# A change to a kernel

A Trainium2 kernel in Tile. Each change is traced through the code before it is run; then its result is given, and at the end why.

## The inputs

The reference program's inputs, by name, type and shape:

~~~text
L0_attn_x: float32 [2, 1024, 512]
L0_attn_ln_gamma: float32 [512]
L0_attn_ln_beta: float32 [512]
L0_attn_W_in: float32 [512, 8]
L0_attn_b_in: float32 [8]
L0_attn_decay_logit: float32 [8]
L0_attn_W_out: float32 [8, 512]
L0_attn_b_out: float32 [512]
L0_attn_D_skip: float32 [512]
L0_attn_W_down: float32 [512, 8]
L0_attn_b_down: float32 [8]
L0_attn_W_up: float32 [8, 512]
L0_attn_b_up: float32 [512]
L0_ffn_W1: float32 [2048, 512]
L0_ffn_W2: float32 [512, 2048]
L0_ffn_W3: float32 [2048, 512]
L1_attn_W_qkv: float32 [1536, 512]
L1_attn_b_qkv: float32 [1536]
L1_attn_W_out: float32 [512, 512]
L1_attn_b_out: float32 [512]
L1_ffn_w_gate: float32 [512, 2048]
L1_ffn_w_up: float32 [512, 2048]
L1_ffn_w_down: float32 [2048, 512]
~~~

## The kernel

This version passes the check below. Parts that the changes do not touch are left out, as marked.

~~~python
import math
from contextlib import ExitStack
import concourse.bass as bass
import concourse.tile as tile
from concourse import mybir
from concourse.masks import make_identity
from concourse._compat import with_exitstack
F32 = mybir.dt.float32
BF16 = mybir.dt.bfloat16
AF = mybir.ActivationFunctionType
ALU = mybir.AluOpType
PSUM = bass.MemoryType.PSUM
P = 128
B, S, D = 2, 1024, 512
N = B * S
TT = 512
NTT = N // TT
NJ = TT // P
KC = D // P
HID = 2048
G = 4
GW = HID // G
NC = HID // P
R = 8
NH, HD = 16, 32
HG = NH * HD // P
QT = S // P
EPS = 1e-5
MASKED = -1e30
@with_exitstack
def two_layers(ctx: ExitStack, tc: tile.TileContext, t: dict, out: bass.AP):
    nc = tc.nc
    cst = ctx.enter_context(tc.tile_pool(name="cst", bufs=1))
# ... lines 34 to 39 stand in the diff
    def ps_wide(name):
        nonlocal wides
        wides += 1
        return ps_pair(name, wides % 3)
    def ps_bank(name, which):
        return ps.tile([P, 512], F32, tag=f"bank{which}", name=name)
    def ps_tr(name):
        return ps_wide(name)[:, 0, :].rearrange("p (k c) -> p k c", c=P)
    x1 = {}
    def load_x(i):
        x1[i] = res.tile([P, NJ, D], F32, tag=f"x1_{i}", name=f"x1_{i}")
# ... lines 51 to 56 stand in the diff
    bqk = cst.tile([P, 2 * HG], F32, name="bqk")
    bo = cst.tile([P, D], F32, name="bo_bc")
    mhalf = cst.tile([P, 4], F32, name="mhalf")
    nc.gpsimd.memset(mhalf, -0.5)
    def rstd(dst, var, name):
        n = var.shape[1]
        ve = sm.tile([P, 4], F32, tag="ve", name=f"ve_{name}")
        nc.vector.tensor_scalar_add(ve[:, :n], var, EPS)
        nc.gpsimd.tensor_tensor(dst, ve[:, :n], mhalf[:, :n], ALU.pow)
    def statistics(mv, rs, src, n, name):
        st = sm.tile([P, 4, 6], F32, tag="st", name=f"st_{name}")
        for j in range(n):
# ... lines 69 to 84 stand in the diff
            nc.tensor.transpose(pt[:, k, :], src[:, k * P : (k + 1) * P], ident)
        d = dst[:, :, j * P : (j + 1) * P]
        if act:
            nc.scalar.copy(d, pt)
        else:
            nc.vector.tensor_copy(d, pt)
    def combine_x(pool, x, y, name):
# ... lines 92 to 102 stand in the diff
        ]
        nc.gpsimd.tensor_add(s[0], w2[:, :, :2, :], w2[:, :, 2:, :])
        nc.gpsimd.tensor_sub(s[1], s[0], w1[:, :, :2, :])
        nc.gpsimd.tensor_sub(s[2], w1[:, :, :2, :], w2[:, :, :2, :])
        nc.gpsimd.tensor_sub(s[3], w1[:, :, 2:, :], s[1])
        return s
    def products(pair, a, x, start=False, stop=False):
        for m in range(2):
            for k in range(2):
                nc.tensor.matmul(
# ... lines 113 to 155 stand in the diff
        wqk[hg] = res.tile([P, KC, 2, P], F32, tag="wqk", name=f"wqk_{hg}", bufs=2)
        for m in range(2):
            nc.sync.dma_start(
                out=wqk[hg][:, :, m, :],
                in_=t["WqkvT"][:, m * D + hg * P : m * D + (hg + 1) * P].rearrange(
# ... lines 161 to 163 left out
    with tc.tile_pool(name="a", bufs=1) as a:
        NU = NC // 2
        w13 = {}
        def load_w13(m):
            pool, tag, bufs = (res, "wqk", 2) if m % 5 in (2, 3) else (a, "w13", 3)
# ... lines 169 to 180 stand in the diff
        for q in range(4):
# ... lines 182 to 200 stand in the diff
            return [ps_bank(f"{name}_{n}", n) for n in range(2)]
        turn = 0
        def one_bank(name):
            nonlocal turn
            turn += 1
            return ps_bank(name, turn % 2)
        had = ident
        step = 1
        while step < P:
            nxt = a.tile([P, P], F32, tag="had", name=f"had{step}", bufs=2)
            v0 = had.rearrange("p (n two h) -> p n two h", two=2, h=step)
            v1 = nxt.rearrange("p (n two h) -> p n two h", two=2, h=step)
            nc.gpsimd.tensor_add(v1[:, :, 0, :], v0[:, :, 0, :], v0[:, :, 1, :])
# ... lines 214 to 244 stand in the diff
        )
# ... lines 246 to 256 stand in the diff
            nc.gpsimd.tensor_copy(b_wide, bcol.unsqueeze(2).to_broadcast([P, KC, P]))
            ones = a.tile([P, P], F32, name="ones_a")
            nc.gpsimd.memset(ones, 1.0)
            pw, pc = two_banks("prep")
            for k in range(KC):
                nc.tensor.transpose(
                    pw[:, k * P : (k + 1) * P], wo_aug[:, k * P : (k + 1) * P], ident
# ... lines 264 to 270 left out
            for k in range(KC):
                nc.tensor.matmul(
                    pc[:, 2 * R : 3 * R], ones, wa[:, k, :], start=(k == 0), stop=(k == KC - 1)
                )
            for k in range(KC):
                nc.tensor.matmul(
                    pc[:, 3 * R : 4 * R], wo_t[:, k, :], wa[:, k, :],
                    start=(k == 0), stop=(k == KC - 1),
                )
# ... lines 280 to 303 stand in the diff
        def to_rank(i, n):
            pu = one_bank(f"pu_{n}_{i}")
            for j in range(NJ):
                nc.tensor.transpose(pu[:, j * P : (j + 1) * P], by_rank[:, j, :], ident)
            sb = row(f"u_{i}") if n == 0 else a.tile(
                [P, TT], F32, tag="rank", name=f"rank_{i}", bufs=2
# ... lines 310 to 314 left out
        def branch_in(i):
            pp = one_bank(f"pp_{i}").rearrange("p (j e) -> p j e", e=P)
            for j in range(NJ):
                for k in range(KC):
                    nc.tensor.matmul(
                        pp[:, j, : 3 * R], xt0[i][:, k, j * P : (j + 1) * P], wp[:, k, :],
                        start=(k == 0), stop=(k == KC - 1),
                    )
            low[i] = sm.tile([P, NJ, 3 * R], F32, tag="low", name=f"low_{i}")
            nc.scalar.copy(low[i], pp[:, :, : 3 * R])
        def branch_scan(i):
            v = by_rank.rearrange("p j (r e) -> p j r e", e=32)
            for j in range(NJ):
                nc.vector.scalar_tensor_tensor(
                    v[:, j, :, :R], spread(low[i][:, j, :R]), s2[i][:, j : j + 1],
                    spread(c_io[:, :R]), ALU.mult, ALU.add,
                )
            u = to_rank(i, 0)
            ht[i] = a.tile([P, TT], F32, tag="ht", name=f"ht_{i}", bufs=2)
            first = (i * TT) % S == 0
            nc.vector.tensor_tensor_scan(
# ... lines 336 to 394 stand in the diff
            up = i in hf_t and (i, half) not in joined
            if up:
                joined.add((i, half))
            banks = two_banks(f"acc_{n}_{i}_{half}")
            for bank, j in zip(banks, js):
# ... lines 400 to 404 left out
            if up:
                for bank, j in zip(banks, js):
                    rows = slice(32 * j, 32 * j + R + 1)
# ... lines 408 to 411 left out
            for bank, j in zip(banks, js):
                r = x1[i][:, j, :]
                nc.vector.tensor_add(r, r, bank)
        joined = set()
        def some_downs(n):
            for _ in range(min(n, len(downs))):
                down(*downs.pop(0))
# ... lines 419 to 469 stand in the diff
                if m < 4 * NU:
                    load_w13(m)
# ... lines 472 to 477 stand in the diff
            (0, m): b.tile([P, S], F32, tag=f"qk{m}", name=f"qk{m}_0", bufs=3) for m in range(2)
        }
        vals = {(0, 0, 0): b.tile([P, D], F32, tag="v", name="v_0_0_0", bufs=12)}
        wv = b.tile([P, KC, D], F32, tag="wvo", name="wv")
        nc.sync.dma_start(
            out=wv, in_=t["WqkvT"][:, 2 * D :].rearrange("(k p) c -> p k c", p=P)
# ... lines 484 to 489 left out
        nc.gpsimd.affine_select(
            out=mask, in_=mask, compare_op=ALU.is_ge, fill=MASKED,
            base=0, pattern=[[-1, P]], channel_multiplier=1,
        )
        identb = b.tile([P, P], BF16, name="identb")
        nc.vector.tensor_copy(identb, ident)
        onesb = b.tile([P, P], BF16, name="onesb")
        nc.gpsimd.memset(onesb, 1.0)
        ones = b.tile([P, HD], F32, name="ones")
        nc.gpsimd.memset(ones, 1.0)
        parts3 = [b.tile([P, QT, 4, HD], BF16, name=f"parts_{i}") for i in range(2)]
# ... lines 501 to 516 stand in the diff
        def piece(name, lhs, rhs, done):
            got = []
            def part(n):
                if n == 0:
                    got.append(ps_bank(name, 1))
# ... lines 522 to 541 left out
        def values(bb, n, j):
            def done(pv):
                if (bb, n, j) not in vals:
                    vals[bb, n, j] = b.tile(
                        [P, D], F32, tag="v", name=f"v_{bb}_{n}_{j}", bufs=12
                    )
                nc.vector.tensor_add(vals[bb, n, j], pv, bv)
            return piece(
                f"pv_{bb}_{n}_{j}", lambda k: xt1[2 * bb + n][:, k, j * P : (j + 1) * P],
                lambda k: wv[:, k, :], done,
            )
        tops, negs = {}, {}
        def maxima(u, qt, c):
            q, k = qk[u, 0], qk[u, 1]
            if qt == 0:
                tops[u] = sm.tile([P, 2, QT, 4], F32, tag="tops", name=f"tops_{u}", bufs=2)
            e = min((qt + 1) * P - c * 512, 512)
            pair = [ps_wide(f"m_{u}_{qt}_{c}_{p}") for p in range(2)]
            for h in range(4):
                rows = slice(h * HD, (h + 1) * HD)
                nc.tensor.matmul(
                    pair[h // 2][:, h % 2, :e], q[rows, qt * P : (qt + 1) * P],
                    k[rows, c * 512 : c * 512 + e], start=True, stop=True,
                )
            for p in range(2):
                if c == qt // 4:
                    d = pair[p][:, :, e - P : e]
                    nc.vector.tensor_add(d, d, mask.unsqueeze(1).to_broadcast([P, 2, P]))
                nc.vector.tensor_reduce(
# ... lines 571 to 601 stand in the diff
            pair = [ps_wide(f"s_{name}_{p}") for p in range(2)]
            for h in range(4):
                rows = slice(h * HD, (h + 1) * HD)
                nc.tensor.matmul(
                    pair[h // 2][:, h % 2, s:], k[rows, kt * P : (kt + 1) * P], q[rows, cols],
                    start=True, stop=False,
                )
# ... lines 609 to 615 stand in the diff
            for p in range(2):
                if kt == 0:
                    pt = b.tile([P, 2, 512], F32, tag=f"acc{p}", name=f"acc_{name}_{p}", bufs=2)
                else:
                    pt = b.tile([P, 2, 512], F32, tag="pt", name=f"pt_{name}_{p}", bufs=5)
# ... lines 621 to 631 left out
        held, sums = {}, {}
        def gather(u, j, kt, s, pts):
            bb, hg = units[u]
# ... lines 635 to 638 left out
            last = kt == 4 * j + 3
            v = vals[bb, kt // NJ, kt % NJ][:, hg * P : (hg + 1) * P]
            for h in range(4):
                rows = slice(h * HD, (h + 1) * HD)
                nc.tensor.matmul(
                    po[rows, s:], v[:, rows], pts[h // 2][:, h % 2, s:],
# ... lines 645 to 658 stand in the diff
                    pw[rows, :], ones, sums[u, j][h // 2][:, h % 2, :],
                    start=True, stop=True, tile_position=(0, h * HD),
                )
            inv[u, j] = b.tile([P, 512], F32, tag="inv", name=f"inv_{u}_{j}", bufs=1)
            nc.scalar.copy(inv[u, j], pw)
        def divide(u, j, q):
# ... lines 665 to 672 left out
        def project_out(m):
# ... lines 674 to 676 left out
            return piece(
                f"po_{m}",
                lambda k: att[m // QT * HG + k, m // NJ % 2][:, m % NJ * P : (m % NJ + 1) * P],
                lambda k: wout[:, k, :], done,
            )
        first = [
            (u, qt, c) for u in range(len(units)) for qt in range(QT) for c in range(qt // 4 + 1)
        ]
# ... lines 685 to 696 stand in the diff
                    rest.append((lo, per * u - ahead - 1, project(u, x // 2, x % 2)))
# ... lines 698 to 711 stand in the diff
        def load_first_gu(m):
            w = first_gu[0, m] = res.tile([P, 2, KC, P], F32, tag="wqk", name=f"gu_0_{m}", bufs=2)
            nc.sync.dma_start(out=w, in_=t["gu"][m])
# ... lines 715 to 729 stand in the diff
                ready = [x for x in rest if x[0] <= n]
                if not ready:
                    return False
                x = min(ready, key=lambda x: x[1])
                rest.remove(x)
# ... lines 735 to 745 stand in the diff
                > last - n
                for last in {x[1] for x in rest}
            )
        for x in range(4):
# ... lines 750 to 775 stand in the diff
                f(*args)
    with tc.tile_pool(name="c", bufs=1, reuse_waits="tile") as c_:
        units = [(pb, g, half) for pb in range(2) for g in range(G) for half in range(2)]
        gu_w = dict(first_gu)
        def load_gu(n, m):
            pb, g, half = units[n]
# ... lines 782 to 794 left out
            hi = c_.tile([P, 2, TT], F32, tag="hi", name=f"hi_{name}")
            lo = c_.tile([P, 2, TT], F32, tag="lo", name=f"lo_{name}")
            first = c_.tile([P, 4, TT], BF16, tag="first", name=f"first_{name}")
# ... lines 798 to 826 left out
        tt = None
# ... lines 828 to 834 left out
        def some_downs(n):
            for _ in range(min(n, len(downs))):
                down(*downs.pop(0))
        for n, (pb, g, half) in enumerate(units):
# ... lines 839 to 845 stand in the diff
                load_down(0)
            if half == 0:
                h = [
                    c_.tile([P, 4, TT], F32, tag="h", name=f"h_{n}_{m}", bufs=4) for m in range(2)
                ]
            def hook(at):
                if at < 3 or half == 0 and at > 4:
# ... lines 853 to 860 stand in the diff
                load_gu(n + 2, 0)
                load_gu(n + 2, 1)
            if half == 0 and n + 2 < len(units):
                load_down(n // 2 + 1)
            if half == 1:
                for m, i in enumerate((i0, i1)):
# ... lines 867 to 883 left out
    def at_groups(rows, fill=0.0):
# ... lines 885 to 890 left out
    row = np.ones((R + 2, D), np.float32)
# ... lines 892 to 901 left out
        "decay": at_groups(v["L0_attn_decay_logit"].reshape(R, 1), -1e4),
# ... lines 903 to 907 left out
        "Wo_by": at_groups(row),
# ... lines 909 to 934 left out
~~~

## The check

Each version is built for the chip and then run in the instruction-level simulator with its race detector on. The run must end, and the outputs must be finite and agree with the reference within bounds. A version can fail by a data race, a semaphore race, a deadlock, NaN or inf, wrong values, a read of memory that it has not written, or a refusal by the build. The simulator fills memory that was never written with NaN and refuses most reads of bytes that still belong to an earlier tile. Tile gives a tile its slot at its first write; tiles of one tag take their slots in the order in which the code first writes them, while other ready work may be reordered; a deadlock over slots is found when the kernel is built.

## Change 1, to the kernel above

~~~diff
--- before.py
+++ after.py
@@ -34,6 +34,22 @@
     res = ctx.enter_context(tc.tile_pool(name="res", bufs=1))
     sm = ctx.enter_context(tc.tile_pool(name="sm", bufs=3))
     ps = ctx.enter_context(tc.tile_pool(name="ps", bufs=1, space=PSUM))
+    def mark():
+        return len(nc.cur_bb.bb.instructions)
+    def in_program_order(start):
+        engines = [e.engine for e in (nc.tensor, nc.vector, nc.scalar, nc.gpsimd)]
+        last = {}
+        for ins in nc.cur_bb.bb.instructions[start:]:
+            if ins.engine in engines:
+                if ins.engine in last:
+                    tc.add_manual_dep(
+                        ins, last[ins.engine],
+                        mybir.DependencyInfo(
+                            mybir.DependencyClass.NoSync, mybir.DependencyReason.DATA
+                        ),
+                        reason="program order",
+                    )
+                last[ins.engine] = ins.name
     wides = 0
     def ps_pair(name, which):
         return ps.tile([P, 2, 512], F32, tag=f"wide{which}", name=name)
@@ -51,6 +67,7 @@
         for j in range(NJ):
             r = i * TT + j * P
             nc.sync.dma_start(out=x1[i][:, j, :], in_=t["x"][r : r + P, :])
+    start0 = mark()
     load_x(0)
     ident = cst.tile([P, P], F32, name="ident")
     make_identity(nc, ident)
@@ -69,16 +86,12 @@
             nc.vector.bn_stats(st[:, j, :], src[:, j, :])
             nc.vector.bn_aggr(mv[:, j, :], st[:, j, :])
         rstd(rs, mv[:, :, 1], name)
-    def scaled(dst, src, mv, rs, j):
-        nc.vector.tensor_scalar(
-            dst, src, mv[:, j, 0:1], rs[:, j : j + 1], ALU.subtract, ALU.mult
+    def offsets(nm, mv, rs):
+        nc.vector.scalar_tensor_tensor(nm, mv[:, :, 0], -1.0, rs, ALU.mult, ALU.mult)
+    def scaled(dst, src, nm, rs, j):
+        nc.scalar.activation(
+            dst, src, AF.Identity, scale=rs[:, j : j + 1], bias=nm[:, j : j + 1]
         )
-    def normalize(dst, src, n, name):
-        mv = sm.tile([P, 4, 2], F32, tag="mv", name=f"mv_{name}")
-        rs = sm.tile([P, 4], F32, tag="rs", name=f"rs_{name}")
-        statistics(mv[:, :n], rs[:, :n], src, n, name)
-        for j in range(n):
-            scaled(dst[:, j, :], src[:, j, :], mv, rs, j)
     def transpose_row(dst, src, j, bank, act):
         pt = bank.rearrange("p (k c) -> p k c", c=P)
         for k in range(KC):
@@ -92,11 +105,14 @@
         tt = [
             pool.tile([P, 2, TT], F32, tag=f"t{n}", name=f"t{n}_{name}") for n in (1, 2, 4)
         ]
-        nc.vector.tensor_sub(tt[0], y[:, :2, :], x[:, :2, :])
-        nc.vector.tensor_sub(tt[1], y[:, 2:, :], tt[0])
-        nc.vector.tensor_sub(y[:, :2, :], y[:, 2:, :], y[:, :2, :])
-        nc.vector.tensor_sub(tt[2], x[:, 2:, :], tt[1])
-        return tt[0], tt[1], y[:, :2, :], tt[2]
+        tt.insert(2, y[:, :2, :])
+        def first():
+            nc.vector.tensor_sub(tt[0], y[:, :2, :], x[:, :2, :])
+            nc.vector.tensor_sub(tt[1], y[:, 2:, :], tt[0])
+        def second():
+            nc.vector.tensor_sub(tt[2], y[:, 2:, :], y[:, :2, :])
+            nc.vector.tensor_sub(tt[3], x[:, 2:, :], tt[1])
+        return tt, first, second
     def combine_w(pool, w1, w2, name):
         s = [
             pool.tile([P, 2, 2, P], F32, tag=f"s{m}", name=f"s{m}_{name}") for m in range(1, 5)
@@ -113,43 +129,47 @@
                     pair[:, m, :], a[:, m, k, :], x[:, k, :],
                     start=start and k == 0, stop=stop and k == 1, skip_group_check=True,
                 )
-    def activate(h, e, pair):
-        nc.vector.tensor_add(e, e, pair)
-        nc.scalar.activation(h, e[:, 0, :], AF.Silu)
-        nc.vector.tensor_mul(h, h, e[:, 1, :])
-    def gate_up(pool, name, w1, w2, x, y, tt, h, hook, first=False):
-        s = combine_w(pool, w1, w2, name)
+    def gate_up(pool, name, w1, w2, s, x, y, tt, h, hook, order="", first=None):
         e = [pool.tile([P, 2, TT], F32, tag=f"e{m}", name=f"e{m}_{name}") for m in range(1, 4)]
         pa, pb, pc = (ps_pair(f"p{m}_{name}", m) for m in range(3))
-        def second():
+        def gate(h, e, pair):
+            nc.vector.tensor_add(e, e, pair)
+            nc.scalar.activation(h, e[:, 0, :], AF.Silu)
+        def up(h, e):
+            nc.vector.tensor_mul(h, h, e[:, 1, :])
+        def other_half():
             products(pb, w1[:, :, 2:, :], x[:, 2:, :], start=True, stop=True)
-            activate(h(0, 0), e[0], pb)
+            gate(h(0, 0), e[0], pb)
             hook(3)
+            up(h(0, 0), e[0])
         products(pa, w1[:, :, :2, :], x[:, :2, :], start=True)
         nc.scalar.copy(e[0], pa)
         hook(0)
-        if first:
-            second()
-            tt = tt()
+        if order == "early":
+            other_half()
+            y, tt = first()
         products(pc, s[0], tt[0], start=True)
         hook(1)
         products(pa, s[1], tt[1])
         nc.scalar.copy(e[1], pa)
         hook(2)
-        if not first:
-            second()
+        if not order:
+            other_half()
         products(pa, s[2], tt[2])
         nc.scalar.copy(e[2], pa)
+        gate(h(1, 1), e[2], pc)
+        if order == "late":
+            other_half()
         hook(4)
-        activate(h(1, 1), e[2], pc)
+        up(h(1, 1), e[2])
         products(pc, s[3], y[:, 2:, :], stop=True)
-        activate(h(0, 1), e[1], pc)
+        gate(h(0, 1), e[1], pc)
         hook(5)
+        up(h(0, 1), e[1])
         products(pa, w2[:, :, 2:, :], tt[3], stop=True)
         nc.scalar.activation(h(1, 0), pa[:, 0, :], AF.Silu)
         nc.vector.tensor_mul(h(1, 0), h(1, 0), pa[:, 1, :])
         hook(6)
-        return tt
     xt0, xt1 = {}, {}
     wqk = {}
     def load_qk(hg):
@@ -169,12 +189,15 @@
             w13[m] = pool.tile([P, 2, KC, P], F32, tag=tag, name=f"w13_{m}", bufs=bufs)
             nc.sync.dma_start(out=w13[m], in_=t["W13"][m % NC])
         w2h = a.tile([P, 4, NC, P], F32, name="w2h")
-        def const(name, shape, bc=False):
+        def const(name, shape, bc=False, queue=nc.sync):
             sb = a.tile(shape, F32, name=f"{name}_sb")
-            nc.sync.dma_start(out=sb, in_=t[name].partition_broadcast(P) if bc else t[name])
+            queue.dma_start(out=sb, in_=t[name].partition_broadcast(P) if bc else t[name])
             return sb
-        gcol, bcol, dcol = (const(n, [P, KC]) for n in ("gcol", "bcol", "dcol"))
-        w_io = const("W_io", [P, KC, 2 * R])
+        gcol, dcol, w_io, dlogit = (
+            const(n, shape, queue=nc.scalar) for n, shape in (
+                ("gcol", [P, KC]), ("dcol", [P, KC]), ("W_io", [P, KC, 2 * R]), ("decay", [P, 1])
+            )
+        )
         load_w13(0)
         load_x(1)
         load_w13(1)
@@ -182,19 +205,19 @@
             nc.sync.dma_start(out=w2h[:, q], in_=t["W2q"][q])
             if q < 3:
                 load_w13(q + 2)
+        bcol = const("bcol", [P, KC])
         b_io = const("b_io", [P, 2 * R], True)
-        dlogit = const("decay", [P, 1])
         gd = const("gamma", [P, D], True)
         wo_aug, wup_aug = const("Wo_aug", [P, D]), const("Wup_aug", [P, D])
         def row(name):
             return a.tile([P, D], F32, tag="row", name=name, bufs=3)
+        factors = {}
         for name in ("dskip", "Wo_by"):
-            tmp = row(f"{name}_tmp")
+            factors[name] = row(f"{name}_tmp")
             nc.sync.dma_start(
-                out=tmp, in_=t[name].partition_broadcast(P) if name == "dskip" else t[name]
-            )
-            m = gd if name == "dskip" else wo_aug
-            nc.gpsimd.tensor_mul(m, m, tmp)
+                out=factors[name],
+                in_=t[name].partition_broadcast(P) if name == "dskip" else t[name],
+            )
         nc.sync.dma_start(out=bqk, in_=t["bqk"])
         nc.sync.dma_start(out=bo, in_=t["bo"].partition_broadcast(P))
         def two_banks(name):
@@ -214,31 +237,30 @@
             nc.gpsimd.tensor_sub(v1[:, :, 1, :], v0[:, :, 0, :], v0[:, :, 1, :])
             had = nxt
             step *= 2
-        def fwht_w2(q):
-            eng, tags = (nc.gpsimd, ("x1_2", "x1_3")) if q == 1 else (nc.vector, ("xt_2", "xt_3"))
-            bufs = [res.tile([P, NC, P], F32, tag=tag, name=f"w2{tag}_{q}") for tag in tags]
+        w2x = {}
+        def fwht_rows(q):
+            tags = ("x1_2", "x1_3") if q % 2 else ("xt_2", "xt_3")
+            w2x[q] = [res.tile([P, NC, P], F32, tag=tag, name=f"w2{tag}_{q}") for tag in tags]
             for c in range(0, NC, 4):
                 bank = one_bank(f"pw_{q}_{c}")
                 nc.tensor.matmul(bank, had, w2h[:, q, c : c + 4, :], start=True, stop=True)
                 nc.scalar.activation(
-                    bufs[0][:, c : c + 4, :].rearrange("p c d -> p (c d)"), bank,
+                    w2x[q][0][:, c : c + 4, :].rearrange("p c d -> p (c d)"), bank,
                     AF.Copy, scale=1.0 / math.sqrt(HID),
                 )
-            src = bufs[0]
-            for n, step in enumerate((1, 2, 4, 8)):
-                dst = w2h[:, q] if n == 3 else bufs[(n + 1) % 2]
-                v0 = src.rearrange("p (n two h) d -> p n two h d", two=2, h=step)
-                v1 = dst.rearrange("p (n two h) d -> p n two h d", two=2, h=step)
-                eng.tensor_add(v1[:, :, 0], v0[:, :, 0], v0[:, :, 1])
-                eng.tensor_sub(v1[:, :, 1], v0[:, :, 0], v0[:, :, 1])
-                src = dst
+        def fwht_step(q, n):
+            src = w2x[q][n % 2]
+            dst = w2h[:, q] if n == 3 else w2x[q][(n + 1) % 2]
+            v0 = src.rearrange("p (n two h) d -> p n two h d", two=2, h=1 << n)
+            v1 = dst.rearrange("p (n two h) d -> p n two h d", two=2, h=1 << n)
+            nc.vector.tensor_add(v1[:, :, 0], v0[:, :, 0], v0[:, :, 1])
+            nc.vector.tensor_sub(v1[:, :, 1], v0[:, :, 0], v0[:, :, 1])
         wp = a.tile([P, KC, 3 * R], F32, name="wp")
         woa = a.tile([P, R], F32, name="woa")
         c_io = a.tile([P, 2 * R], F32, name="c_io")
         cs_a = a.tile([P, R], F32, name="cs_a")
         decay = a.tile([P, 1], F32, name="decay_sig")
         by_rank = a.tile([P, NJ, P], F32, name="by_rank")
-        nc.scalar.activation(decay, dlogit, AF.Sigmoid)
         nc.gpsimd.memset(by_rank, 0.0)
         nc.gpsimd.memset(
             by_rank.rearrange("p j (r e) -> p j r e", e=32)[:, :, :, R : R + 2], 1.0
@@ -246,11 +268,15 @@
         nc.gpsimd.memset(woa, 0.0)
         def per_dim(v):
             return v.unsqueeze(2).to_broadcast([P, KC, R])
-        nc.gpsimd.tensor_mul(wp[:, :, :R], w_io[:, :, :R], per_dim(gcol))
-        nc.gpsimd.tensor_mul(wp[:, :, R : 2 * R], w_io[:, :, R:], per_dim(gcol))
-        nc.gpsimd.tensor_mul(wp[:, :, 2 * R :], wp[:, :, R : 2 * R], per_dim(gcol))
-        nc.gpsimd.tensor_mul(wp[:, :, 2 * R :], wp[:, :, 2 * R :], per_dim(dcol))
+        def prepare_first():
+            nc.scalar.activation(decay, dlogit, AF.Sigmoid)
+            nc.gpsimd.tensor_mul(wp[:, :, :R], w_io[:, :, :R], per_dim(gcol))
+            nc.gpsimd.tensor_mul(wp[:, :, R : 2 * R], w_io[:, :, R:], per_dim(gcol))
+            nc.gpsimd.tensor_mul(wp[:, :, 2 * R :], wp[:, :, R : 2 * R], per_dim(gcol))
+            nc.gpsimd.tensor_mul(wp[:, :, 2 * R :], wp[:, :, 2 * R :], per_dim(dcol))
         def prepare():
+            nc.gpsimd.tensor_mul(gd, gd, factors["dskip"])
+            nc.gpsimd.tensor_mul(wo_aug, wo_aug, factors["Wo_by"])
             wa = wp[:, :, R : 2 * R]
             b_wide, wo_t = row("b_wide"), row("wo_t")
             b_wide, wo_t = (v.rearrange("p (k c) -> p k c", c=P) for v in (b_wide, wo_t))
@@ -280,24 +306,27 @@
             nc.vector.tensor_add(c_io, b_io, pc[:, : 2 * R])
             nc.vector.tensor_copy(cs_a, pc[:, 2 * R : 3 * R])
             nc.vector.tensor_copy(woa[:32, :], pc[:32, 3 * R : 4 * R])
-        mv0 = [sm.tile([P, NJ, 2], F32, name=f"mv0_{i}", bufs=1) for i in range(NTT)]
-        rs0 = [sm.tile([P, NJ], F32, name=f"rs0_{i}", bufs=1) for i in range(NTT)]
-        mvy = [sm.tile([P, NJ, 2], F32, name=f"mvy_{i}", bufs=1) for i in range(NTT)]
-        sty = [sm.tile([P, NJ, 6], F32, name=f"sty_{i}", bufs=1) for i in range(NTT)]
-        s2, low, ht, hf_t = {}, {}, {}, {}
+        def stats_tiles(name, *shape):
+            return [sm.tile([P, NJ, *shape], F32, name=f"{name}_{i}", bufs=1) for i in range(NTT)]
+        mv0, rs0, nm0 = stats_tiles("mv0", 2), stats_tiles("rs0"), stats_tiles("nm0")
+        mvy, sty = stats_tiles("mvy", 2), stats_tiles("sty", 6)
+        s2, low, ht, hf_t, xr, ys = {}, {}, {}, {}, {}, {}
+        def ln_stats(i, half):
+            js = slice(2 * half, 2 * half + 2)
+            statistics(mv0[i][:, js], rs0[i][:, js], x1[i][:, js, :], 2, f"a{i}_{half}")
         def ln_in(i, half, act=None):
             js = slice(2 * half, 2 * half + 2)
             if half == 0:
                 xt0[i] = res.tile([P, KC, TT], F32, tag=f"xt_{i}", name=f"xt0_{i}")
-            statistics(mv0[i][:, js], rs0[i][:, js], x1[i][:, js, :], 2, f"a{i}_{half}")
+            offsets(nm0[i][:, js], mv0[i][:, js], rs0[i][:, js])
             z = a.tile([P, 2, D], F32, tag="z", name=f"z0_{i}_{half}")
             for m in range(2):
                 j = 2 * half + m
-                scaled(z[:, m, :], x1[i][:, j, :], mv0[i], rs0[i], j)
+                scaled(z[:, m, :], x1[i][:, j, :], nm0[i], rs0[i], j)
             for m, bank in enumerate(two_banks(f"pt_a{i}_{half}")):
-                transpose_row(xt0[i], z[:, m, :], 2 * half + m, bank, act or m)
+                transpose_row(xt0[i], z[:, m, :], 2 * half + m, bank, act if act is not None else m)
             if half:
-                s2[i] = sm.tile([P, NJ], F32, tag="s2", name=f"s2_{i}", bufs=2)
+                s2[i] = sm.tile([P, NJ], F32, tag="s2", name=f"s2_{i}", bufs=4)
                 nc.vector.tensor_mul(s2[i], mv0[i][:, :, 1], rs0[i])
                 nc.vector.tensor_mul(s2[i], s2[i], rs0[i])
                 rstd(s2[i], s2[i], f"s{i}")
@@ -336,59 +365,75 @@
                 ht[i], decay.to_broadcast([P, TT]), u,
                 0.0 if first else ht[i - 1][:, TT - 1 : TT], ALU.mult, ALU.add,
             )
-        def branch_out(i, half):
-            banks = two_banks(f"pe_{i}_{half}")
-            for bank, j in zip(banks, (2 * half, 2 * half + 1)):
-                rows = slice(32 * j, 32 * j + R + 2)
-                nc.tensor.matmul(
-                    bank, ht[i][rows, j * P : (j + 1) * P], wo_aug[rows, :],
-                    start=True, stop=True,
-                )
-            for bank, j in zip(banks, (2 * half, 2 * half + 1)):
-                x, y = row(f"xn_{i}_{j}"), row(f"y_{i}_{j}")
-                scaled(x, x1[i][:, j, :], mv0[i], rs0[i], j)
-                nc.gpsimd.tensor_mul(y, x, gd)
-                nc.vector.scalar_tensor_tensor(
-                    y, y, s2[i][:, j : j + 1], bank, ALU.mult, ALU.add
-                )
-                nc.gpsimd.tensor_add(y, y, x)
-                nc.vector.bn_stats(sty[i][:, j, :], y)
-                nc.vector.bn_aggr(mvy[i][:, j, :], sty[i][:, j, :])
-                nc.gpsimd.tensor_add(x1[i][:, j, :], x1[i][:, j, :], y)
+        def load_again(i, j):
+            r = i * TT + j * P
+            xr[i, j] = row(f"xr_{i}_{j}")
+            nc.sync.dma_start(out=xr[i, j], in_=t["x"][r : r + P, :])
+        def branch_scale(i, j):
+            x = xr[i, j]
+            scaled(x, x, nm0[i], rs0[i], j)
+            ys[i, j] = row(f"y_{i}_{j}")
+            nc.gpsimd.tensor_mul(ys[i, j], x, gd)
+        def branch_out(i, j):
+            bank = one_bank(f"pe_{i}_{j}")
+            rows = slice(32 * j, 32 * j + R + 2)
+            nc.tensor.matmul(
+                bank, ht[i][rows, j * P : (j + 1) * P], wo_aug[rows, :], start=True, stop=True
+            )
+            y = ys[i, j]
+            nc.vector.scalar_tensor_tensor(y, y, s2[i][:, j : j + 1], bank, ALU.mult, ALU.add)
+            nc.gpsimd.tensor_add(y, y, xr.pop((i, j)))
+        def branch_add(i, j):
+            y = ys.pop((i, j))
+            nc.vector.bn_stats(sty[i][:, j, :], y)
+            nc.vector.bn_aggr(mvy[i][:, j, :], sty[i][:, j, :])
+            nc.gpsimd.tensor_add(x1[i][:, j, :], x1[i][:, j, :], y)
+        s3 = {}
+        def each(v):
+            return v.unsqueeze(2).to_broadcast([P, NJ, R])
+        def alike(v):
+            return v.unsqueeze(1).to_broadcast([P, NJ, R])
         def branch_mlp(i):
             ph = one_bank(f"ph_{i}").rearrange("p (j e) -> p j e", e=P)
             for j in range(NJ):
                 nc.tensor.matmul(
                     ph[:, j, :R], ht[i][:, j * P : (j + 1) * P], woa, start=True, stop=True
                 )
-            s3 = sm.tile([P, NJ], F32, tag="rs", name=f"s3_{i}")
-            rstd(s3, mvy[i][:, :, 1], f"y{i}")
-            def each(v):
-                return v.unsqueeze(2).to_broadcast([P, NJ, R])
-            def alike(v):
-                return v.unsqueeze(1).to_broadcast([P, NJ, R])
+            s3[i] = sm.tile([P, NJ], F32, tag="rs", name=f"s3_{i}")
+            rstd(s3[i], mvy[i][:, :, 1], f"y{i}")
             q, m = low[i][:, :, R : 2 * R], low[i][:, :, 2 * R :]
             nc.vector.tensor_mul(m, m, each(s2[i]))
             nc.vector.tensor_add(q, q, m)
             nc.vector.tensor_add(q, q, ph[:, :, :R])
             nc.vector.tensor_mul(m, each(mvy[i][:, :, 0]), alike(cs_a))
             nc.vector.tensor_sub(q, q, m)
-            nc.vector.tensor_mul(q, q, each(s3))
+        def branch_relu(i):
+            q = low[i][:, :, R : 2 * R]
+            nc.vector.tensor_mul(q, q, each(s3[i]))
             nc.vector.tensor_add(q, q, alike(c_io[:, R:]))
             v = by_rank.rearrange("p j (r e) -> p j r e", e=32)
             for j in range(NJ):
                 nc.vector.tensor_scalar_max(v[:, j, :, :R], spread(q[:, j, :]), 0.0)
         def branch_rank(i):
             hf_t[i] = to_rank(i, 1)
+        mv1 = [sm.tile([P, NJ, 2], F32, name=f"mv1_{i}", bufs=1) for i in range(2)]
+        rs1 = [sm.tile([P, NJ], F32, name=f"rs1_{i}", bufs=1) for i in range(2)]
+        def ln_next_stats(i, half):
+            js = slice(2 * half, 2 * half + 2)
+            statistics(mv1[i][:, js], rs1[i][:, js], x1[i][:, js, :], 2, f"d{i}_{half}")
         def ln_next(i, half):
+            js = slice(2 * half, 2 * half + 2)
             z = a.tile([P, 2, D], F32, tag="z", name=f"z_{i}_{half}")
-            normalize(z, x1[i][:, 2 * half : 2 * half + 2, :], 2, f"d{i}_{half}")
+            nm = sm.tile([P, 2], F32, tag="nm", name=f"nm_{i}_{half}")
+            offsets(nm, mv1[i][:, js], rs1[i][:, js])
+            for m in range(2):
+                scaled(z[:, m, :], x1[i][:, 2 * half + m, :], nm, rs1[i][:, js], m)
             if half == 0:
                 xt1[i] = res.tile([P, KC, TT], F32, tag=f"xt_{i}", name=f"xt1_{i}")
             for m, bank in enumerate(two_banks(f"pt_d{i}_{half}")):
                 transpose_row(xt1[i], z[:, m, :], 2 * half + m, bank, m)
-            if half:
-                nc.gpsimd.tensor_add(x1[i], x1[i], bo.unsqueeze(1).to_broadcast([P, NJ, D]))
+            for j in range(2 * half, 2 * half + 2):
+                nc.gpsimd.tensor_add(x1[i][:, j, :], x1[i][:, j, :], bo)
         h0, downs = {}, []
         def down(n, i, half):
             h, js = h0[n, i], (2 * half, 2 * half + 1)
@@ -419,51 +464,85 @@
         between = {}
         def put0(n, at, *what):
             between.setdefault((n, at), []).append(what)
-        for i in range(2):
-            put0(0, 3, branch_in, i)
-        for q in range(4):
-            put0(q // 2, 4 + 2 * (q % 2), fwht_w2, q)
+        put0(0, 3, branch_in, 0)
+        for q, n in enumerate(((0, 1), (0, 4), (1, 2), (1, 4))):
+            put0(*n, fwht_rows, q)
+            for m in range(4):
+                n, at = (0, (2, 4, 5, 6)[m]) if q == 0 else divmod(4 * q + 3 + m, 7)
+                put0(n, at, fwht_step, q, m)
         put0(1, 0, prepare)
-        put0(1, 3, load_x, 2)
-        put0(1, 3, load_x, 3)
+        put0(1, 5, branch_scan, 0)
+        put0(2, 2, branch_scan, 1)
+        put0(2, 6, load_x, 2)
+        put0(2, 6, load_x, 3)
         for base in (0, NU):
-            i = 2 * base // NU
-            put0(base + 1, 1, branch_scan, i)
-            put0(base + 1, 2, branch_scan, i + 1)
-            for n, at in enumerate((3, 4, 5, 6) if base else (3, 5, 6, 6)):
-                put0(base + 1, at, branch_out, i + n // 2, n % 2)
-            for n in range(2):
-                put0(base + 2, 2 * n, branch_mlp, i + n)
-                put0(base + 2, 2 * n + 2, branch_rank, i + n)
-        for n in range(4):
-            put0(NU - 3 + n // 2, 1 + 4 * (n % 2), ln_in, 2 + n // 2, n % 2)
-            put0(NU + 2 + n // 2, (2, 5)[n % 2], ln_next, n // 2, n % 2)
+            i, d = 2 * base // NU, 1 if base else 3
+            if base:
+                put0(base, 1, branch_scan, i)
+                put0(base, 5, branch_scan, i + 1)
+            for m in range(2 * NJ):
+                n, at = base + d + m // 2, 3 * (m % 2)
+                for f in (load_again, branch_scale, branch_out, branch_add):
+                    put0(n, at, f, i + m // NJ, m % NJ)
+                    at += 1
+            for m in range(2):
+                n = base + d + 2 * m + 2
+                for at, f in enumerate((branch_mlp, branch_relu, branch_rank)):
+                    put0(n, at, f, i + m)
+        for m in range(4):
+            i, half = m // 2, m % 2
+            n = NU - 3 + i
+            put0(n, 3 * half, ln_stats, 2 + i, half)
+            put0(n, 3 * half + 2, ln_in, 2 + i, half)
+            put0(NU + 1 + m, 1, ln_next_stats, i, half)
+            put0(NU + 1 + m, 3, ln_next, i, half)
         put0(NU - 1, 1, branch_in, 2)
-        put0(NU - 1, 5, branch_in, 3)
+        put0(NU - 1, 3, branch_in, 3)
+        for half in range(2):
+            ln_stats(0, half)
         for half in range(2):
             ln_in(0, half, True)
+        prepare_first()
         for half in range(2):
-            ln_in(1, half, True)
-        tt = None
+            ln_stats(1, half)
+        tt, next_tt, second = None, None, None
+        def begin():
+            nonlocal tt
+            for half in range(2):
+                ln_in(1, half, True)
+            tt, make_first, make_second = combine_x(a, xt0[0], xt0[1], "a0")
+            make_first()
+            branch_in(1)
+            make_second()
+            return xt0[1], tt
+        def unit_weights(n):
+            w1, w2 = w13.pop(2 * n), w13.pop(2 * n + 1)
+            return w1, w2, combine_w(a, w1, w2, f"a{n}")
+        weights_of = {0: unit_weights(0)}
         for n in range(2 * NU):
             i0 = 2 * (n // NU)
-            x, y = xt0[i0], xt0[i0 + 1]
-            if n == 0:
-                tt = lambda: combine_x(a, xt0[0], xt0[1], "a0")
-            if n == NU:
-                tt = combine_x(a, x, y, "a1")
             for m in range(2):
                 h0[n, i0 + m] = a.tile(
                     [P, 2, TT], F32, tag="h0", name=f"h0_{n}_{i0 + m}", bufs=6
                 )
+            if n == NU:
+                tt = next_tt
+                second()
             def hook(at):
+                nonlocal second, next_tt
                 for f, *args in between.pop((n, at), ()):
                     f(*args)
                 if n >= 3:
                     some_downs((1, 1, 0, 1, 1, 1, 3)[at] if n < 5 else (0, 0, 0, 1, 1, 0, 2)[at])
-            tt = gate_up(
-                a, f"a{n}", w13.pop(2 * n), w13.pop(2 * n + 1), x, y, tt,
-                lambda m, i: h0[n, i0 + i][:, m, :], hook, n == 0,
+                if at == 5 and n + 1 < 2 * NU:
+                    weights_of[n + 1] = unit_weights(n + 1)
+                if (n, at) == (NU - 1, 5):
+                    next_tt, first, second = combine_x(a, xt0[2], xt0[3], "a1")
+                    first()
+            gate_up(
+                a, f"a{n}", *weights_of.pop(n), xt0[i0], xt0.get(i0 + 1), tt,
+                lambda m, i: h0[n, i0 + i][:, m, :], hook,
+                {0: "early", 2: "late"}.get(n, ""), begin,
             )
             downs += [(n, i0 + i, half) for i in range(2) for half in range(2)]
             for m in (2 * n + 5, 2 * n + 6):
@@ -472,6 +551,7 @@
         load_qk(0)
         load_qk(1)
         some_downs(len(downs))
+    in_program_order(start0)
     first_gu = {}
     with tc.tile_pool(name="b", bufs=1, reuse_waits="tile") as b:
         qk = {
@@ -501,16 +581,32 @@
         for z in parts3:
             nc.gpsimd.memset(z, 0.0)
         last_z = {}
-        def ln_last(i, half):
+        mv_l = [sm.tile([P, NJ, 2], F32, name=f"mv_l_{i}", bufs=1) for i in range(2)]
+        rs_l, nm_l = (
+            [sm.tile([P, NJ], F32, name=f"{n}_l_{i}", bufs=1) for i in range(2)]
+            for n in ("rs", "nm")
+        )
+        def last_stats(i, j):
+            st = sm.tile([P, 4, 6], F32, tag="st", name=f"st_l_{i}_{j}")
+            nc.vector.bn_stats(st[:, 0, :], x1[i][:, j, :])
+            nc.vector.bn_aggr(mv_l[i - 2][:, j, :], st[:, 0, :])
+            if j % 2:
+                js = slice(j - 1, j + 1)
+                rstd(rs_l[i - 2][:, js], mv_l[i - 2][:, js, 1], f"l{i}_{j}")
+        def last_norm(i, half):
+            js = slice(2 * half, 2 * half + 2)
+            nm, rs = nm_l[i - 2][:, js], rs_l[i - 2][:, js]
+            offsets(nm, mv_l[i - 2][:, js], rs)
             z = last_z[i, half] = b.tile([P, 2, D], F32, tag="pt", name=f"z_{i}_{half}", bufs=5)
-            normalize(z, x1[i][:, 2 * half : 2 * half + 2, :], 2, f"d{i}_{half}")
-            if half:
-                nc.gpsimd.tensor_add(x1[i], x1[i], bo.unsqueeze(1).to_broadcast([P, NJ, D]))
-        def ln_row(i, j):
+            for m in range(2):
+                r = x1[i][:, 2 * half + m, :]
+                scaled(z[:, m, :], r, nm, rs, m)
+                nc.gpsimd.tensor_add(r, r, bo)
+        def last_row(i, j):
             if j == 0:
                 xt1[i] = res.tile([P, KC, TT], F32, tag=f"xt_{i}", name=f"xt1_{i}")
             transpose_row(
-                xt1[i], last_z[i, j // 2][:, j % 2, :], j, ps_bank(f"pt_d{i}_{j}", 1), j % 2
+                xt1[i], last_z[i, j // 2][:, j % 2, :], j, ps_wide(f"pt_d{i}_{j}")[:, 0, :], j % 2
             )
         att = {}
         units = [(bb, hg) for bb in range(B) for hg in range(HG)]
@@ -571,31 +667,31 @@
                     out=tops[u][:, c, qt, 2 * p : 2 * p + 2], in_=pair[p][:, :, :e],
                     axis=mybir.AxisListType.X, op=ALU.max,
                 )
-        def shifts(u):
-            top = tops.pop(u)
-            nc.vector.tensor_tensor(
-                top[:, 0, QT // 2 :], top[:, 0, QT // 2 :], top[:, 1, QT // 2 :], ALU.max
-            )
+        left = {}
+        def larger(u):
+            top = tops[u][:, :, NJ:]
+            nc.vector.tensor_tensor(top[:, 0], top[:, 0], top[:, 1], ALU.max)
+        def shift_part(u, half, m):
+            qs = slice(half * NJ, (half + 1) * NJ)
+            if m == 0:
+                left[u, half] = sm.tile([P, 2, NJ, 4], F32, tag="left", name=f"left_{u}_{half}")
+            top = left[u, half][:, m - 1] if m else tops[u][:, 0, qs]
+            z = parts3[u % 2][:, qs, :, m]
+            nc.scalar.mul(z, top, -1.0)
+            if m < 2:
+                nc.gpsimd.tensor_add(left[u, half][:, m], top, z)
+        def shift_rows(u, half):
             z = parts3[u % 2]
-            rest = sm.tile([P, 2, QT, 4], F32, tag="rest", name=f"rest_{u}", bufs=2)
-            nc.vector.tensor_scalar_mul(z[:, :, :, 0], top[:, 0], -1.0)
-            nc.vector.scalar_tensor_tensor(
-                rest[:, 0], top[:, 0], -1.0, z[:, :, :, 0], ALU.mult, ALU.subtract
-            )
-            nc.vector.tensor_copy(z[:, :, :, 1], rest[:, 0])
-            nc.vector.tensor_sub(rest[:, 1], rest[:, 0], z[:, :, :, 1])
-            nc.vector.tensor_copy(z[:, :, :, 2], rest[:, 1])
-        def shift_rows(u):
-            z = parts3[u % 2]
-            px = ps_bank(f"px_{u}", 1).bitcast(BF16).rearrange("p (t c) -> p t c", c=P)
-            for qt in range(QT):
+            px = ps_wide(f"px_{u}_{half}")[:, 0, :].bitcast(BF16)
+            px = px.rearrange("p (t c) -> p t c", c=P)
+            for qt in range(NJ):
                 nc.tensor.transpose(
-                    px[:, qt, :], z[:, qt].rearrange("p h e -> p (h e)"), identb
-                )
-            negs[u] = b.tile([P, S], BF16, tag="neg", name=f"neg_{u}", bufs=2)
-            nc.vector.tensor_copy(negs[u], px.rearrange("p t c -> p (t c)"))
+                    px[:, qt, :], z[:, half * NJ + qt].rearrange("p h e -> p (h e)"), identb
+                )
+            negs[u, half] = b.tile([P, TT], BF16, tag="neg", name=f"neg_{u}_{half}", bufs=4)
+            nc.vector.tensor_copy(negs[u, half], px[:, :NJ].rearrange("p t c -> p (t c)"))
         def weights(u, j, kt):
-            q, k, neg = qk[u, 0], qk[u, 1], negs[u]
+            q, k, neg = qk[u, 0], qk[u, 1], negs[u, j]
             name = f"{u}_{j}_{kt}"
             s = max(0, kt - 4 * j) * P
             cols = slice(j * 512 + s, (j + 1) * 512)
@@ -609,7 +705,7 @@
             for h in range(4):
                 rows = slice(h * HD, h * HD + 3)
                 nc.tensor.matmul(
-                    pair[h // 2][:, h % 2, s:], onesb[rows, :], neg[rows, cols],
+                    pair[h // 2][:, h % 2, s:], onesb[rows, :], neg[rows, s:],
                     start=False, stop=True,
                 )
             got = []
@@ -645,14 +741,15 @@
                     start=(kt == 0), stop=last, tile_position=(0, h * HD),
                 )
             if kt:
+                eng = nc.vector if per * u + 4 * j + kt + ahead >= len(second) else nc.gpsimd
                 for acc, pt in zip(sums[u, j], pts):
-                    nc.gpsimd.tensor_add(acc[:, :, s:], acc[:, :, s:], pt[:, :, s:])
+                    eng.tensor_add(acc[:, :, s:], acc[:, :, s:], pt[:, :, s:])
             if last:
                 att[u, j] = b.tile([P, 512], F32, tag="att", name=f"att_{u}_{j}", bufs=12)
                 nc.scalar.copy(att[u, j], po)
         inv = {}
         def total(u, j):
-            pw = ps_bank(f"w_{u}_{j}", 1)
+            pw = ps_wide(f"w_{u}_{j}")[:, 0, :]
             for h in range(4):
                 rows = slice(h * HD, (h + 1) * HD)
                 nc.tensor.matmul(
@@ -685,12 +782,20 @@
         second = [
             (u, j, kt) for u in range(len(units)) for j in range(2) for kt in range(4 * j + 4)
         ]
-        per, ahead = len(second) // len(units), 14
-        rest, fixed = [], {}
+        per, ahead = len(second) // len(units), 13
+        rest, fixed, middle = [], {}, {}
         def put(n, *what):
             fixed.setdefault(n, []).append(what)
+        def put_mid(n, *what):
+            middle.setdefault(n, []).append(what)
         for u in range(len(units)):
-            rest.append((per * u - 2, per * u - 1, [(shift_rows, u)]))
+            for half in range(2):
+                n = per * u - ahead + (3, 11)[half]
+                if half:
+                    put_mid(n + 1, larger, u)
+                for m in range(3):
+                    put_mid(n + 2 + m, shift_part, u, half, m)
+                put(n + 4, shift_rows, u, half)
             if u:
                 lo = per * (u - 2) if u > 1 else -ahead
                 for x in range(4):
@@ -698,14 +803,14 @@
             if u > 1:
                 put(per * (u - 2) - 1, load_qk, units[u][1])
             for j in range(2):
-                n = per * u + 8 * j + 3
-                rest.append((n + 3, n + 4, [(total, u, j)]))
+                put(min(per * u + 8 * j + 7, per * len(units) + 2), total, u, j)
         for x in range(4):
-            rest.append((-ahead, x - 2, values(0, 0, x)))
-            rest.append((-ahead, x - 1, values(0, 1, x)))
-            put(3 * x - 1, ln_last, 2 + x // 2, x % 2)
+            rest.append((-ahead, x, values(0, 0, x)))
+            rest.append((-ahead, 7 + x, values(0, 1, x)))
             for j in range(2):
-                rest.append((3 * x + 1, 3 * x + 3, [(ln_row, 2 + x // 2, 2 * (x % 2) + j)]))
+                put(2 * x + j - 12, last_stats, 2 + x // 2, 2 * (x % 2) + j)
+                put(2 * x - 9, last_row, 2 + x // 2, 2 * (x % 2) + j)
+            put(2 * x - 10, last_norm, 2 + x // 2, x % 2)
             rest.append((per, per * 4 + x, values(1, 0, x)))
             rest.append((per * 3 + 5 + x, per * 4 + 2 + x, values(1, 1, x)))
         put(per * 4 + 5, load_out)
@@ -715,15 +820,11 @@
         for m in range(2):
             put(per * 6, load_first_gu, m)
         for m in range(QT):
-            lo, hi = (per * 4 + 7, per * 6 + 2)
-            if m >= NJ:
-                lo, hi = per * 6 + 4 * (m - NJ + 1), per * 8 - 1
+            lo, hi = (per * 5 + 6, per * 6 + 3) if m < NJ else (per * 6, per * 8 - 6)
             rest.append((lo, hi, project_out(m)))
         def do_first(n):
             u, qt, c = first[n]
             maxima(u, qt, c)
-            if n + 1 == len(first) or first[n + 1][0] != u:
-                shifts(u)
         open_parts = []
         def one_part(n):
             if not open_parts:
@@ -735,11 +836,13 @@
                 open_parts.extend(x[2])
             f, *args = open_parts.pop(0)
             f(*args)
-            if f == total:
-                u, j = args
-                for q in range(4):
-                    put(n + 1 + q // 2, divide, u, j, q)
             return True
+        def what_is_fixed(n):
+            for f, *args in fixed.pop(n, ()):
+                f(*args)
+                if f == total:
+                    for q in range(4):
+                        put(n + 1 + (q * 2 // 3 if n < len(second) else 0), divide, *args, q)
         def late(n):
             return any(
                 sum(len(x[2]) for x in rest if x[0] <= n and x[1] <= last) + len(open_parts)
@@ -750,26 +853,31 @@
             for f, *args in project(0, x // 2, x % 2):
                 f(*args)
         behind = None
+        start = mark()
         for n in range(-ahead, len(second)):
             now = weights(*second[n]) if n >= 0 else None
+            for f, *args in middle.pop(n, ()):
+                f(*args)
             if behind is not None:
                 gather(*behind)
             behind = now
+            if n < 0:
+                one_part(n)
             if n + ahead < len(first):
                 do_first(n + ahead)
-            one_part(n)
+            if n >= 0 or n % 2:
+                one_part(n)
             while late(n) and one_part(n):
                 pass
-            for f, *args in fixed.pop(n, ()):
-                f(*args)
+            what_is_fixed(n)
+        in_program_order(start)
         gather(*behind)
         n = len(second)
         for m in range(QT, QT + NJ):
             rest.append((n, n + 9, project_out(m)))
         while rest or open_parts or fixed:
             one_part(n)
-            for f, *args in fixed.pop(n, ()):
-                f(*args)
+            what_is_fixed(n)
             n += 1
         for m in range(QT + NJ, N // P):
             for f, *args in project_out(m):
@@ -839,7 +947,9 @@
             i0, i1 = 2 * pb, 2 * pb + 1
             x, y = xt1[i0], xt1[i1]
             if g == half == 0:
-                tt = combine_x(c_, x, y, f"c{pb}")
+                tt, *make = combine_x(c_, x, y, f"c{pb}")
+                for f in make:
+                    f()
             if n == 0:
                 for m in range(2, 6):
                     load_gu(m // 2, m % 2)
@@ -853,8 +963,9 @@
                     some_steps(4)
                 if at in (4, 6):
                     some_downs(1 if at == 4 else 3)
+            w1, w2 = gu_w.pop((n, 0)), gu_w.pop((n, 1))
             gate_up(
-                c_, f"c{n}", gu_w.pop((n, 0)), gu_w.pop((n, 1)), x, y, tt,
+                c_, f"c{n}", w1, w2, combine_w(c_, w1, w2, f"c{n}"), x, y, tt,
                 lambda m, i: h[i][:, 2 * half + m, :], hook,
             )
             if 1 <= n and n + 2 < len(units):
~~~

### Trace

1. Hunks in order.
 - `mark`/`in_program_order`: NoSync edges between neighbouring instructions of PE, DVE, ACT and Pool; used over phase a and over the attention loop.
 - `offsets`/`scaled`: normalisation moves to ACT as `scale*x+bias`.
 - `combine_x` is split in two; t4 is still written last.
 - `gate_up`: `activate` becomes `gate`+`up`, with orders "", early and late; `combine_w` is hoisted.
 - Constants: some loads go on the ACT queue; the factors stay in `row` until `prepare`.
 - `fwht_rows`/`fwht_step`: tags x1_2/x1_3 and xt_2/xt_3.
 - `branch_*` is split; `x` is reloaded into `row`.
 - Phase a gets a new hook schedule.
 - Phase b: `last_*`, `shift_part`, half-size `negs` (bufs 4), `total` on wide banks, `ahead` 13, a `middle` table.
 - Phase c: calls adapted.

2. Edge direction. The call is `tc.add_manual_dep(ins, last[ins.engine], ...)`, so the later instruction names the earlier one. That is the form used for queueing an instruction behind another: the edge runs from the later to the earlier. Every edge points backwards in program order, so they form no cycle alone. A cycle needs a slot freed only by work that is itself held behind the waiting instruction.

3. Tag `h0`, bufs 6. Units 0, 1 and 2 hold six tiles, and downs begin at n=3 with counts (1,1,0,1,1,1,3). Hooks 0 and 1 run (0,0,0) and (0,0,1), freeing h0[0,0] before `gate(h(0,0), e[0], pb)`. Hook 3 runs (0,1,0). Then `gate(h(1,1), e[2], pc)` first writes h0[3,1], before hook(4) runs (0,1,1). Is that a deadlock? The waiting instruction is ACT's Silu. The releasing ones are PE matmuls, and no edge joins the engines. On PE they follow `products(pa, s[2], tt[2])`, which needs only earlier work, such as the ACT copy of `pa`. Their banks were emptied by the DVE adds of hook 3, which precede this gate's DVE add. At (3,4) the listed work is `branch_scale(0,1)`, ACT and Pool only, with no PE instruction. The matmuls are ready work, so the slot frees. At n=4 only units 2 and 3 remain at the end of the downs of unit 1, and from n=5 there is ample room.

4. Late order, n=2: `h0[2,1]` is written before `h0[2,0]`. Slots go by first write and two of six are free, so order does not matter.

5. Weights hoist. `weights_of[n + 1] = unit_weights(n + 1)` runs in hook 5, overwriting s1..s4 (bufs 1). The last reader in unit n is `products(pc, s[3], y[:, 2:, :], stop=True)`, before hook 5. Loads: 0..4 at first, then 2n+5 and 2n+6; hook 5 of n needs 2n+2 and 2n+3, loaded by then for n=0 (2,3), n=1 (4,5) and n=14 (30,31).

6. `combine_x`. `second` overwrites y[:, :2] by `tt[2]`. In `begin`, `branch_in(1)` reads xt0[1] between the two calls. For a1, `branch_in` 2 and 3 sit at (7,1) and (7,3), and `second()` runs at n=8. `first()` at (7,5) writes t1 and t2, whose last products are already passed; the remaining product of unit 7 reads tt[3] (t4), written only by `second()`. Values are kept.

7. Mid-group reads: `gate(h(1,1), e[2], pc)` reads pc before s[3] is accumulated, as the arithmetic needs; the PSUM rules of the Trainium skill allow a synchronised read in the middle of a group. PE's flags are unchanged, and hooks use only bank0/bank1.

8. fwht. Rows at (0,1),(0,4),(1,2),(1,4). Steps: q=0 at (0,2),(0,4),(0,5),(0,6); q=1 at (1,0..3); q=2 at (1,4..6),(2,0); q=3 at (2,1..4). q=3 reuses x1_2 after (1,3); `load_x(2)` at (2,6) follows (2,4); the first down is at n=3. xt0[2] appears at (5,2).

9. Branches. By `prepare` at (1,0) the two factor tiles are read by the `gd` and `wo_aug` products before `wo_t` is written, so `row` (3) suffices. Each xr/y pair finishes by `branch_add` before the next pair. ht_2 at (8,1) follows `branch_mlp(0)` at (5,0); low_3 at (7,3) follows relu(0) at (5,1). by_rank is rewritten at (8,1) after rank(1) at (7,2). Are the `up` joins still met? rank(1) exists from (7,2), and unit 6's downs for i=1 run at (7,6); all downs for i=0 and 1 finish in n=8, before `ln_next_stats` at (9,1). `s2` has bufs 4. The reloaded x matters because downs already change x1, and t["x"] holds the original.

10. ACT normalisation: `nm = mean*-1*rs`, then rs*x+nm equals (x-mean)*rs. Per-partition pointer scale and bias are legal operands of an ACTIVATE by the Trainium skill's ScalarE page. mv, rs and nm are written by `statistics` and `offsets` before each use.

11. Attention, per=12. `maxima` of half 0 ends at n=12u-10; parts at 12u-8..-6, rows at 12u-6. Half 1 ends at 12u-2; `larger` 12u-1, parts 12u..12u+2, rows 12u+2, first use 12u+4. For u=0 all are at least -13, the loop's start. Splitting: z0=-top, left0=top+z0, z1=-left0: the same sum. `neg` is 512 wide and `neg[rows, s:]` matches cols. Neg bufs 4 cover two units.

12. `last_*`: for x=0 stats at -12,-11, norm -10, rows -9; for x=3 stats -6,-5, norm -4, rows -3. The four z tiles in `pt` are gone before n=0. Project for u=1 is due by -2, first read at -1.

13. acc: (u+1,0) at 12u+12 follows total(u,0) at 12u+7; (u+1,1) at 12u+16 follows total(u,1) at 12u+15. inv, bufs 1: divides of 12u+15 end at 12u+18, next total 12u+19. att, bufs 12: index 12 is written in the gather of n=76; `project_out` 0..3 is due by 75 and frees four slots, exactly the four still needed. vals(1,1,0) from 41 follows the gather of (3,1,0) at 41. The last total at 98 and its divides at 99 are drained by the `while`.

14. bank1: total, rows and transposes moved to `ps_wide`, so a `piece` open over several trips keeps bank1. Each wide tile is emptied by instructions written before its next use, so program order cannot trap it. The lines that set `po`'s bank are left out. New SBUF tiles are small; the total cannot be formed.

15. Weighing: the riskiest access is the h0[3,1] write before hook(4), closed by `some_downs` issuing matmuls on PE, which no edge ties to that Silu. Nothing traced fails; a pass is the forecast, with slot deadlock at the build as the remaining risk.

Verdict before the run: it passes the check (chance of passing: 77 in 100).

### Result

The version passed the check. It also gave the right result on a Trainium2 chip.

## Why change 1 passed

A near version deadlocked:

~~~text
DeadlockException: Deadlock detected!
Tile w13_19_1530 (needed by I-1531, InstDMACopy from kernel.py::190) is waiting for a slot of tag 'w13' of pool 'a' (bufs=3); all of that tag's slots are held by w13_14_987, w13_15_1189, w13_16_1191.
Tile s2_3_1322 (needed by I-1323, InstTensorTensor from kernel.py::330) is waiting for a slot of tag 's2' of pool 'sm' (bufs=2); all of that tag's slots are held by s2_1_338, s2_2_1149.
Tile w13_22_1654 (needed by I-1655, InstDMACopy from kernel.py::190) is waiting for a slot of tag 'wqk' of pool 'res' (bufs=2); all of that tag's slots are held by w13_17_1362, w13_18_1364.
[cut]
~~~

From that version to this one:

~~~diff
--- before.py
+++ after.py
@@ -327,5 +327,5 @@
                 transpose_row(xt0[i], z[:, m, :], 2 * half + m, bank, act if act is not None else m)
             if half:
-                s2[i] = sm.tile([P, NJ], F32, tag="s2", name=f"s2_{i}", bufs=2)
+                s2[i] = sm.tile([P, NJ], F32, tag="s2", name=f"s2_{i}", bufs=4)
                 nc.vector.tensor_mul(s2[i], mv0[i][:, :, 1], rs0[i])
                 nc.vector.tensor_mul(s2[i], s2[i], rs0[i])
~~~

The easiest place to break was tag `s2`. In `ln_in`, s2_3 is first written by the DVE `tensor_mul` at (6,5). s2_1 still has a reader: `branch_mlp(1)` at (7,0), through `each(s2[i])`, also on DVE. `in_program_order(start0)` ties that later DVE reader behind the earlier write. The line `tag="s2", name=f"s2_{i}", bufs=4` gives each of the four chunks its own slot, so the write waits for no release.

With `bufs=2` s2_2, at (5,5), takes the slot of s2_0, which `branch_mlp(0)` at (5,0) has finished with. s2_3 then needs the slot of s2_1, whose reader is queued behind the write itself. The message names this: s2_3_1322, needed by an InstTensorTensor, waits while s2_1_338 and s2_2_1149 hold both slots. The two w13 waits listed with it likely follow from it, since the `s2` line is all that differs; the list is cut.

The rule comes from the code's NoSync edges and the message. The kernel before the change also had `bufs=2`: there `branch_mlp(1)` ran at (2,2), ahead of the `ln_in` calls of chunks 2 and 3, and there were no program-order edges.

The trace in hindsight. The forecast was right. No step's conclusion was found false; step 10 is loose in naming only `statistics` for mv and rs, since in phase b `last_stats` writes `mv_l` and `rs_l`. The deciding place was only touched: step 9 says "`s2` has bufs 4" and does not set s2_3's first write at (6,5) against the read of s2_1 by `branch_mlp(1)` at (7,0). Step 15 ranks the h0[3,1] write as riskiest; that access is sound, since the releasing matmuls are on PE, as step 3 says. Step 2 named the right pattern, a slot freed only by work held behind the waiting instruction, but it was not applied to `s2`. The pass settles for this build the slot doubts over `h0`, `inv`, `att` and `vals`, and the SBUF total that step 14 left open. Step 14 rests partly on left-out lines for the bank of `po`.

To carry over. When a change adds program-order edges on an engine and moves a tile's last reader later, check for each tag that the write needing a reused slot does not precede, on that same engine, the last reader of the tile holding it.
